# A change to a kernel

A Trainium2 kernel in raw Bass for eight cores. Each change is traced through the code before it is run; then its result is given, and at the end why.

## The inputs

The reference program's inputs, by name, type and shape, before any split over the cores:

~~~text
L0_attn_x: float32 [2, 1024, 128]
L0_attn_qkv_w: float32 [128, 384]
L0_attn_qkv_b: float32 [384]
L0_attn_w1w: float32 [128, 64]
L0_attn_w2w: float32 [128, 64]
L0_attn_r1w: float32 [128, 64]
L0_attn_r2w: float32 [128, 64]
L0_attn_memv_w: float32 [128, 128]
L0_attn_memv_b: float32 [128]
L0_attn_memg_w: float32 [128, 16]
L0_attn_memg_b: float32 [16]
L0_attn_mem_scale: float32 [16]
L0_attn_out_w: float32 [128, 128]
L0_attn_out_b: float32 [128]
L0_ffn_Wg: float32 [128, 8]
L0_ffn_W1: float32 [8, 128, 512]
L0_ffn_b1: float32 [8, 512]
L0_ffn_W2: float32 [8, 512, 128]
L0_ffn_b2: float32 [8, 128]
L1_attn_q_w: float32 [128, 128]
L1_attn_q_b: float32 [128]
L1_attn_k_w: float32 [128, 128]
L1_attn_k_b: float32 [128]
L1_attn_v_w: float32 [128, 128]
L1_attn_v_b: float32 [128]
L1_attn_o_w: float32 [128, 128]
L1_attn_o_b: float32 [128]
L1_ffn_ln1_g: float32 [128]
L1_ffn_ln1_b: float32 [128]
L1_ffn_Wqkv: float32 [128, 384]
L1_ffn_bqkv: float32 [384]
L1_ffn_Wo: float32 [128, 128]
L1_ffn_bo: float32 [128]
L1_ffn_ln2_g: float32 [128]
L1_ffn_ln2_b: float32 [128]
L1_ffn_gate_w: float32 [128, 8]
L1_ffn_W1: float32 [8, 128, 512]
L1_ffn_b1: float32 [8, 512]
L1_ffn_W2: float32 [8, 512, 128]
L1_ffn_b2: float32 [8, 128]
L1_ffn_rW1: float32 [128, 512]
L1_ffn_rb1: float32 [512]
L1_ffn_rW2: float32 [512, 128]
L1_ffn_rb2: float32 [128]
L1_ffn_coef_w: float32 [128, 2]
L1_ffn_coef_b: float32 [2]
~~~

## The kernel

This version passes the check below. Parts that the changes do not touch are left out, as marked.

~~~python
from contextlib import ExitStack
import numpy as np
import concourse.bass as bass
from concourse import mybir
ALU = mybir.AluOpType
ACT = mybir.ActivationFunctionType
AX_X = mybir.AxisListType.X
F32 = mybir.dt.float32
BF16 = mybir.dt.bfloat16
F32R = mybir.dt.float32r
P = 128
BATCH, SEQ, DIM = 2, 1024, 128
# ... lines 13 to 19 left out
EXPERTS, FFN = 8, 512
# ... lines 21 to 25 left out
ALL, OWN, QUARTER = range(NT), range(TB), range(TB, TB + QT)
# ... lines 27 to 36 left out
EPS = 1e-5
# ... lines 38 to 43 left out
WARM = 96
# ... lines 45 to 51 left out
VEC = {"f0_b1": 0, "f1_b1": 32, "rb1": 64, "a0_b": 68, "f1_b": 71, "ln1_g": 74, "ln1_b": 75, "ln2_g": 76,
       "ln2_b": 77, "a1_qb": 78, "a1_kb": 79}
# ... lines 54 to 58 left out
def quads(tiles):
    return [tiles[at:at + 4] for at in range(0, len(tiles), 4)]
def offsets(cols):
    out, at = {}, 0
# ... lines 63 to 73 left out
        self.kind = kind
# ... lines 75 to 77 left out
        self.normed = range(QUARTER.stop) if kind == "quarter" else self.key_tiles
        self.out_tiles = QUARTER if kind == "quarter" else self.key_tiles
# ... lines 80 to 121 left out
        last = self.jobs * self.H - 1
# ... lines 123 to 151 left out
        last = max(m for m, e in enumerate(events) if e[0] == "max")
# ... lines 153 to 165 left out
def build(nc, d, out):
    co, nconst = offsets(CONST_COLS)
    mo, nmask = offsets(MASK_COLS)
    CAUSAL, FULL, WINDOW, SHARE = (Mode(kind) for kind in ("causal", "full", "window", "quarter"))
    with ExitStack() as ctx:
        q_dram = nc.dram_tensor("q_stack_dram", (HEADS, ROWS, SEQ), BF16, kind="Internal").ap()
        k_dram = nc.dram_tensor("k_stack_dram", (HEADS, ROWS, PADDED), BF16, kind="Internal").ap()
        def sb(name, shape, dt=F32):
            return ctx.enter_context(nc.sbuf_tensor(name, shape, dt))
        def ps(name, shape):
            return ctx.enter_context(nc.psum_tensor(name, shape, F32))
        def sem(name):
            return ctx.enter_context(nc.semaphore(name))
        X = sb("X", [P, NT, DIM])
        LX = sb("LX", [P, NT, DIM])
        XN = sb("XN", [P, NT, DIM])
        XT = sb("XT", [P, BATCH, PADDED])
        stats = sb("stats", [P, NT, 6])
        mv = sb("mv", [P, NT, 2])
        spread = sb("spread", [P, NT, 2])
        rstd = sb("rstd", [P, NT, 2])
        const = sb("const", [P, nconst])
        nhalf = nmask - mo["later_key"][0]
# ... lines 189 to 192 left out
        halves = sb("halves", [P, 2, P + nhalf], BF16)
        vec_rows = sb("vec_rows", [P, P])
        vec = sb("vec", [P, P])
        b2_0 = sb("b2_0", [WARM, DIM])
        b2_1 = sb("b2_1", [WARM, DIM])
# ... lines 198 to 201 left out
        ident, identb = C("ident"), M("ident")
# ... lines 203 to 212 left out
        out_bias = sb("out_bias", [P, 3, DIM])
        mem_bias = sb("mem_bias", [P, MEM_W])
        a1_vb = sb("a1_vb", [P, DIM])
        vb_wide = sb("vb_wide", [P, 2, P])
        in_window = sb("in_window", [P, 2])
        gate_w = sb("gate_w", [P, EXPERTS + WARM])
        f0_gate, f1_gate = gate_w[:, 0:EXPERTS], gate_w[:, EXPERTS:2 * EXPERTS]
        coef_w = gate_w[:, 2 * EXPERTS:2 * EXPERTS + 2]
# ... lines 221 to 223 left out
        a1_raw = LX_all[:, 1536:2048].rearrange("p (a b) -> p a b", a=4)
        a1_w = sb("a1_w", [P, 4, DIM])
        W1 = [sb(f"W1_{k}", [P, FFN]) for k in range(2)]
        W2 = [sb(f"W2_{k}", [P, FC, DIM]) for k in range(2)]
# ... lines 228 to 234 stand in the diff
        pick2 = sb("pick2", [P, NT, EXPERTS])
# ... lines 236 to 240 left out
        coef = sb("coef", [P, EXPERTS + 1, NT])
        mem_tok = sb("mem_tok", [P, NT, MEM_W])
        memval = mem_tok[:, :, 0:DIM]
        memval_rows = mem_tok[0:WARM].rearrange("e t c -> e (t c)")
        coefT = memval_rows[0:EXPERTS + 1, :]
# ... lines 246 to 250 left out
        V = sb("V", [P, BATCH * HEADS, TB, DH])
# ... lines 252 to 259 left out
        ctx.enter_context(nc.sbuf_tensor("attention_or_experts", [P, 3 * NT * HEADS * LINE + NT * P], F32))
        VW = VW_all[:, 0:BATCH * HEADS * 2 * TB * DH].rearrange("p (b u d) -> p b u d", b=BATCH * HEADS, u=2 * TB)
# ... lines 262 to 272 left out
        negparts = sb("negparts", [P, 2 * PARTS * TB], BF16)
# ... lines 274 to 279 stand in the diff
        Lw, Lr, sq = (VW_all[:, k * n_line:(k + 1) * n_line].rearrange("p (t h c) -> p t h c", t=NT, h=HEADS)
# ... lines 281 to 299 left out
        pV, pU = ([pX[:, m * BLK:(m + 1) * BLK] for m in ms] for ms in (range(2), range(2, 6)))
# ... lines 301 to 307 stand in the diff
        vec_done = sem("vec_done")
        v_ready, v_free = sem("v_ready"), sem("v_free")
        s_ready, s_free = sem("s_ready"), sem("s_free")
        dve_step, pool_step = sem("dve_step"), sem("pool_step")
        var_ready, std_ready = sem("var_ready"), sem("std_ready")
        xn_ready, xt_ready = sem("xn_ready"), sem("xt_ready")
        gate_in, gate_exp = sem("gate_in"), sem("gate_exp")
        picks_ready, coef_ready, coefT_ready = sem("picks_ready"), sem("coef_ready"), sem("coefT_ready")
        w1_in, w2_in = ([sem(f"{name}_{k}") for k in range(2)] for name in ("w1_in", "w2_in"))
        h_ready, gelu_done = sem("h_ready"), sem("gelu_done")
        y_done, y_free = sem("y_done"), sem("y_free")
        bias1_ready = sem("bias1_ready")
# ... lines 320 to 336 left out
        bias_wide, out_bias_ready, biased = sem("bias_wide"), sem("out_bias_ready"), sem("biased")
# ... lines 338 to 346 left out
        LOADS = [
# ... lines 348 to 356 stand in the diff
            (vec_rows[68:71, :], d["L0_attn_qkv_b"].rearrange("(c p) -> c p", p=P)),
# ... lines 358 to 360 left out
            (vec_rows[76:77, :], d["L1_ffn_ln2_g"].unsqueeze(0)),
# ... lines 362 to 367 stand in the diff
            (out_bias[:, 1, :], rows_of("L1_ffn_bo", DIM)),
            (out_bias[:, 2, :], rows_of("L1_attn_o_b", DIM)),
# ... lines 370 to 387 left out
            (a1_raw[:, 0, :], d["L1_attn_q_w"]),
            (a1_raw[:, 1, :], d["L1_attn_k_w"]),
# ... lines 390 to 396 stand in the diff
            "full": dict(w=f1_qkv[:, :], wo=f1_out[:, :], qb=VEC["f1_b"], kb=VEC["f1_b"] + 1, ob=1),
            "window": dict(w=a1_w[:, 0:3, :].rearrange("p a b -> p (a b)"), wo=a1_w[:, 3, :], qb=VEC["a1_qb"],
# ... lines 399 to 404 stand in the diff
        def heads_of(t, mode):
# ... lines 406 to 410 left out
        def tiles_of(a, tiles):
            return a[:, tiles[0]:tiles[-1] + 1]
# ... lines 413 to 436 left out
        block = ctx.enter_context(nc.Block())
        @block.sync
        def _(sp):
            n = Count()
            for q, quad in enumerate(quads(ALL)):
                sp.dma_start(tiles_of(X, quad), tiles_of(x_tok, quad)).then_inc(x_loaded[q], 16)
# ... lines 443 to 454 stand in the diff
                    else:
                        first, second = d["L1_ffn_rW1"], d["L1_ffn_rW2"]
                    if n.w[k]:
                        sp.wait_ge(w1_split[k], n.w[k])
                    sp.dma_start(W1[k][:, :], first).then_inc(w1_in[k], 16)
                    if n.w[k]:
# ... lines 461 to 467 stand in the diff
                    if which:
                        return Kp, K_GROUPS, K_PART, KS, k_dram, b, PADDED
                    return Qp, Q_GROUPS, Q_PART, QS, q_dram, 1 if mode.kind == "quarter" else b, mode.QW
                def copy(j, which):
                    k = j % BUFFERS
                    parts, groups, _, dst, _, src, w = held(which, j)
# ... lines 474 to 513 left out
                for what, j, x in mode.schedule():
# ... lines 515 to 524 left out
                    elif what == "scores" and x == mode.H - 1 and j + BUFFERS < mode.jobs:
                        sp.wait_ge(st_ready, n.g + mode.H * (j + 1))
                        sp.wait_ge(parts_ready, n.parts + 2 * (2 * (j + BUFFERS) // HEADS) + 2)
# ... lines 528 to 531 left out
                for k in range(BUFFERS):
# ... lines 533 to 543 stand in the diff
                    stacks(arg)
                    experts(1, arg.out_tiles)
            sp.wait_ge(x_final, 1)
            sp.dma_start(out_tok, tiles_of(X, QUARTER)).then_inc(out_stored, 16)
            sp.wait_ge(out_stored, 16)
# ... lines 549 to 551 left out
            def link(ins):
                n.step += 1
                ins.then_inc(pool_step, 1)
                pool.wait_ge(pool_step, n.step)
# ... lines 556 to 651 left out
        def _(pe):
            n = Count()
            def v_bank():
                k = n.v
                n.v += 1
                pe.wait_ge(v_free, k + 1)
                return pV[k % 2]
            def s_bank():
                k = n.s
                n.s += 1
                pe.wait_ge(s_free, k + 1)
                return pO[k % 2][:, :]
            def turn4(src):
                bank = s_bank()
                for q, a in enumerate(src):
                    ins = pe.transpose(bank[:, q * P:(q + 1) * P], a, ident)
                ins.then_inc(s_ready, 1)
            def norm_turn(tiles):
                for quad in quads(tiles):
                    n.xn += 1
                    n.xt += 1
                    pe.wait_ge(xn_ready, n.xn)
# ... lines 674 to 688 stand in the diff
                    for which, pick in enumerate((pick1b, pick2b)):
                        bank = v_bank()
                        pe.matmul(bank[:, 0:len(tiles) * EXPERTS], M("before"),
                                  tiles_of(pick, tiles).rearrange("p t e -> p (t e)"),
                                  start=True, stop=False, skip_group_check=True)
# ... lines 694 to 704 left out
                        for m, (w, src, t, to) in enumerate(adds):
                            k = len(to)
                            ins = pe.matmul(bank[:, to[0] * EXPERTS:(to[-1] + 1) * EXPERTS].rearrange("p (t e) -> p t e", t=k),
# ... lines 708 to 730 stand in the diff
                    for m, (wp, xp) in enumerate(((0, 0), (0, 1), (1, 0))):
# ... lines 732 to 744 left out
            def first_up(tiles):
                pe.wait_ge(x_split, n.xs + 1)
                n.w[0] += 1
                pe.wait_ge(w1_split[0], n.w[0])
# ... lines 749 to 769 stand in the diff
                down(units[-1][0] % 2, n.u - 1, width)
                pe.wait_ge(y_free, n.u + 2)
            def project(mode):
# ... lines 773 to 813 left out
            def wide_bias():
                pe.wait_ge(bias_wide, 2)
                bank = v_bank()
                for m, wo in enumerate((a0_out, f1_out)):
                    ins = pe.matmul(bank[:, m * P:(m + 1) * P], vb_wide[:, m, :], wo[:, :], start=True, stop=True)
                ins.then_inc(v_ready, 1)
# ... lines 820 to 915 left out
            def attention(mode):
# ... lines 917 to 919 left out
                U, H = mode.U, mode.H
# ... lines 921 to 974 left out
            def out_proj(mode):
                a = ATTN_OF[mode.kind]
                if mode.kind == "causal":
                    pe.wait_ge(ao_ready, 1)
                for quad in quads(mode.out_tiles):
                    turn4([heads_of(t, mode).rearrange("p h d -> p (h d)") for t in quad])
                for quad in quads(mode.out_tiles):
                    n.aot += 1
                    pe.wait_ge(aot_ready, n.aot)
                    bank = v_bank()
# ... lines 985 to 1018 stand in the diff
            n = Count()
            act.sem_inc(s_free, 2)
            act.sem_inc(gelu_done, FC)
            act.wait_ge(first_loaded, 16 * FIRST)
            act.activation(masks[:, :], mask_in[:, :], ACT.Copy).then_inc(consts_done, 1)
            def s_take():
                k = n.s
                n.s += 1
# ... lines 1027 to 1038 stand in the diff
                        ins = act.activation(dst, bank, ACT.Copy)
                    else:
                        ins = act.activation(dst, bank, ACT.Identity, scale=vec[:, gb:gb + 1], bias=vec[:, gb + 1:gb + 2])
                    ins.then_inc(s_free, 1)
# ... lines 1043 to 1049 stand in the diff
                if layer:
# ... lines 1051 to 1067 stand in the diff
                    act.wait_ge(h_ready, FC * u + (c + 1))
# ... lines 1069 to 1085 stand in the diff
                a = ATTN_OF[mode.kind]
                for m, (which, b, at, width, _) in enumerate(mode.projections):
                    bias = a["kb"] if which else a["qb"]
                    act.wait_ge(v_ready, v0 + m + 1)
                    bank = pV[(v0 + m) % 2][:, 0:width]
                    act.activation(parts_of(which, b, at, width)[0], bank, ACT.Identity,
                                   bias=vec[:, bias:bias + 1]).then_inc(first_part, 1)
# ... lines 1093 to 1121 left out
            def attention(mode):
                H = mode.H
# ... lines 1124 to 1143 left out
            def out_proj(mode):
                for quad in quads(mode.out_tiles):
                    bank = s_take()
                    act.activation(AOT[:, quad[0] * P:(quad[-1] + 1) * P], bank[:, 0:len(quad) * P], ACT.Copy)\
                       .then_inc(s_free, 1)
                    act.wait_ge(s_free, n.s + 2)
                    act.sem_inc(aot_ready, 1)
            def memory():
                act.wait_ge(sig_in, 1)
                act.activation(gates[:, :, :], gates[:, :, :], ACT.Sigmoid).then_inc(sig_out, 1)
                for which in range(2):
                    act.wait_ge(norm_in, which + 1)
                    act.activation(norm[:, :, :], norm[:, :, :], ACT.Sqrt).then_inc(norm_out, 1)
# ... lines 1157 to 1176 stand in the diff
                    project(arg)
                    if arg is CAUSAL:
                        memory()
                    attention(arg)
                    if arg is CAUSAL:
                        memory_gate()
                    out_proj(arg)
                else:
                    norm_turn(arg.normed, VEC["ln1_g"], True)
                    project(arg)
                    attention(arg)
                    out_proj(arg)
                    norm_turn(arg.out_tiles, VEC["ln2_g"])
                    gate(1, arg.out_tiles)
                    experts(1, arg.out_tiles)
        @block.vector
        def _(dve):
            n = Count()
            def link(ins):
                n.step += 1
                ins.then_inc(dve_step, 1)
                dve.wait_ge(dve_step, n.step)
            def v_take():
                k = n.v
# ... lines 1201 to 1233 stand in the diff
                found, rank = tiles_of(g[2], tiles), tiles_of(s1[:, 11], tiles)
                link(dve.tensor_reduce(m, src, AX_X, ALU.max))
                link(dve.tensor_tensor(found, src, bc(m, EXPERTS), ALU.is_equal))
                link(dve.tensor_tensor(found, found, C("rank").unsqueeze(1).broadcast_to([P, len(tiles), EXPERTS]), ALU.mult))
# ... lines 1238 to 1248 stand in the diff
                both = bank[:, 0:len(seen) * step].rearrange("p (t e) -> p t e", t=len(seen))
# ... lines 1250 to 1259 left out
                coefs = coef[:, 0:EXPERTS, tiles[0]:tiles[-1] + 1].rearrange("p e t -> p t e")
# ... lines 1261 to 1274 left out
                else:
# ... lines 1276 to 1290 left out
                    for which, (pick, w) in enumerate(((pick1, w1), (pick2, w2))):
                        bank = v_take()
                        kept = tiles_of(g[2 + which], tiles)
                        dve.scalar_tensor_tensor(kept.rearrange("p t e -> p (t e)"), bank[:, 0:len(tiles) * EXPERTS],
                                                 float(CAPACITY), tiles_of(pick, tiles).rearrange("p t e -> p (t e)"),
                                                 ALU.is_lt, ALU.mult).then_inc(v_free, 1)
# ... lines 1297 to 1308 stand in the diff
                for r, t in enumerate(block):
                    ins = dve.scalar_tensor_tensor(X[:, t, :], pO[u % 2][:, r * P:(r + 1) * P], coef[:, e, t:t + 1],
                                                   X[:, t, :], ALU.mult, ALU.add)
                ins.then_inc(y_free, 1)
# ... lines 1313 to 1321 stand in the diff
                    link(dve.tensor_copy(XS[0][:, b, 0:w], x))
                    dve.tensor_tensor(XS[1][:, b, 0:w], x, XS[0][:, b, 0:w].bitcast(F32), ALU.subtract).then_inc(x_split, 1)
            def split_w1(k):
# ... lines 1325 to 1329 left out
                dve.tensor_tensor(W1S[k][1][:, :], W1[k][:, :], W1S[k][0][:, :].bitcast(F32), ALU.subtract).then_inc(w1_split[k], 1)
# ... lines 1331 to 1341 stand in the diff
                    for b, block in enumerate(blocks):
# ... lines 1343 to 1345 left out
                        elif not single and b == len(blocks) // 4 and e < last:
# ... lines 1347 to 1352 stand in the diff
                    bank = v_take()[:, 0:width]
# ... lines 1354 to 1356 left out
                    bias = a["kb"] if which else a["qb"]
# ... lines 1358 to 1445 left out
            def out_proj(mode):
                n.jobs += 1
                dve.wait_ge(biased, n.jobs)
                for quad in quads(mode.out_tiles):
                    bank = v_take()[:, 0:len(quad) * P]
                    x4, lx4, x1 = (tiles_of(a, quad).rearrange("p t c -> p (t c)") for a in (X, LX, XN))
                    if mode.kind in ("full", "quarter"):
                        dve.tensor_tensor(x1, bank, lx4, ALU.add).then_inc(v_free, 1)
                        dve.wait_ge(v_free, n.v + 2)
                        link(dve.scalar_tensor_tensor(x4, x1, 0.5, x4, ALU.mult, ALU.add))
                    else:
                        dve.tensor_tensor(x4, bank, x4, ALU.add).then_inc(v_free, 1)
                dve.wait_ge(v_free, n.v + 2)
# ... lines 1459 to 1483 left out
            def memory_gate():
                dve.wait_ge(mem_taken, 3 * NT)
                dve.sem_inc(sig_in, 1)
                dve.wait_ge(sig_out, 2)
                link(dve.tensor_tensor(score_in[:, :, :], score_in[:, :, :], gates[:, :, :], ALU.mult))
                link(dve.tensor_reduce(gated[:, :], score_in[:, :, :], AX_X, ALU.add))
                link(dve.tensor_scalar(gated[:, :], gated[:, :], 1.0 / HEADS, None, ALU.mult))
            def add_memory():
                for t in range(NT):
                    a = heads_of(t, CAUSAL)
                    ins = dve.scalar_tensor_tensor(a, memval[:, t, :].rearrange("p (h d) -> p h d", h=HEADS),
                                                   gated[:, t:t + 1], a, ALU.mult, ALU.add)
                link(ins)
                dve.sem_inc(ao_ready, 1)
            def select_quarter():
                mine = tiles_of(X, QUARTER)
                for q in range(SHARES):
                    theirs = X[:, q * QT:(q + 1) * QT, :]
                    pick = C("quarter")[:, q:q + 1]
                    if q == 0:
                        link(dve.tensor_scalar(mine, theirs, pick, None, ALU.mult))
                    else:
                        link(dve.scalar_tensor_tensor(mine, theirs, pick, mine, ALU.mult, ALU.add))
            dve.sem_inc(v_free, 2)
            dve.sem_inc(y_free, 2)
            dve.sem_inc(y_done, 2)
# ... lines 1510 to 1554 stand in the diff
        'L0_attn_out_b', 'L0_ffn_Wg', 'L0_ffn_W1', 'L0_ffn_b1', 'L0_ffn_W2', 'L0_ffn_b2', 'L1_attn_q_w', 'L1_attn_q_b',
# ... lines 1556 to 1560 left out
    at = np.arange(P)
# ... lines 1562 to 1613 left out
~~~

## The check

Each version is built for the chip and then run in the instruction-level simulator with its race detector on. The run must end, and the outputs must be finite and agree with the reference within bounds. A version can fail by a data race, a semaphore race, a deadlock, NaN or inf, wrong values, a read of memory that it has not written, or a refusal by the build. The simulator fills memory that was never written with NaN and refuses most reads of bytes that still belong to an earlier tile. The race detector takes semaphore waits and drains, with what follows from them, as order. Queue order serves between TensorE's matmuls and transposes, except in the row-tile case below; on another engine it does not order a compute instruction's write after an earlier compute instruction's read, whatever the distance. It also counts as data races, when nothing orders them, two engines on one PSUM bank and 32-partition quadrant, reads included; two matmuls from different row tiles of one tiling mode into one bank and quadrant; and two Pool instructions in which different Q7 cores both read or both write the same 16 partitions, the cores being counted from each operand's start partition. A wait on an engine's compute instruction covers its earlier compute instructions. Most reads of SBUF or PSUM bytes last written under another tensor's name are refused, padding included.

## Change 1, to the kernel above

~~~diff
--- before.py
+++ after.py
@@ -228,7 +228,6 @@
         bias1 = [sb(f"bias1_{k}", [P, FC]) for k in range(2)]
         hidden_all = sb("hidden", [P, 2, FC, BLK])
         hidden = [hidden_all[:, k] for k in range(2)]
-        halves_in = hidden_all[:, 0].rearrange("p c b -> p (c b)")[:, 0:2 * (P + nhalf)].rearrange("p (s f) -> p s f", s=2)
         logits = sb("logits", [P, NT, EXPERTS])
         g = [sb(f"gate_{k}", [P, NT, EXPERTS]) for k in range(4)]
         pick1 = sb("pick1", [P, NT, EXPERTS])
@@ -274,6 +273,7 @@
         max_rows = [sb(f"max_rows_{k}", [2 * PARTS * TB, P], BF16) for k in range(2)]
         rden = [sb(f"rden_{k}", [P, TB, 2]) for k in range(2)]
         AO = sb("AO", [P, TB, BATCH * HEADS, DH])
+        halves_in = AO[:, :, :, :].rearrange("p t h d -> p (t h d)")[:, 0:2 * (P + nhalf)].rearrange("p (s f) -> p s f", s=2)
         pts = hidden_all[:, :, :, :].rearrange("p k c b -> p (k c b)")\
             .rearrange("p (t g h c) -> p t g h c", t=NT, g=4, h=HEADS)
         n_line = NT * HEADS * LINE
@@ -301,7 +301,8 @@
         pP = [pX[:, 2 * m * BLK:2 * (m + 1) * BLK].rearrange("p (h f) -> p h f", h=2) for m in range(RING)]
         pO = [ps(f"pO_{k}", [P, BLK]) for k in range(2)]
         first_loaded = sem("first_loaded")
-        loaded = sem("loaded")
+        loaded, vec_loaded = sem("loaded"), sem("vec_loaded")
+        halves_done, a1_done = sem("halves_done"), sem("a1_done")
         x_loaded = [sem(f"x_loaded_{q}") for q in range(len(quads(ALL)))]
         set_up = sem("set_up")
         consts_done = sem("consts_done")
@@ -348,9 +349,6 @@
             (const[:, :], d["consts"][:, 0:nconst]),
             (mask_in[:, :], d["mask_consts"][:, 0:nmask]),
             (f0_gate, d["L0_ffn_Wg"]),
-            (f1_gate, d["L1_ffn_gate_w"]),
-            (coef_w, d["L1_ffn_coef_w"]),
-            (b2_0[0:EXPERTS, :], d["L0_ffn_b2"]),
             (vec_rows[0:32, :], d["L0_ffn_b1"].rearrange("e (c p) -> (e c) p", p=P)),
             (vec_rows[32:64, :], d["L1_ffn_b1"].rearrange("e (c p) -> (e c) p", p=P)),
             (vec_rows[64:68, :], d["L1_ffn_rb1"].rearrange("(c p) -> c p", p=P)),
@@ -362,6 +360,9 @@
             (vec_rows[77:78, :], d["L1_ffn_ln2_b"].unsqueeze(0)),
             (vec_rows[78:79, :], d["L1_attn_q_b"].unsqueeze(0)),
             (vec_rows[79:80, :], d["L1_attn_k_b"].unsqueeze(0)),
+            (f1_gate, d["L1_ffn_gate_w"]),
+            (coef_w, d["L1_ffn_coef_w"]),
+            (b2_0[0:EXPERTS, :], d["L0_ffn_b2"]),
             (b2_1[0:EXPERTS, :], d["L1_ffn_b2"]),
             (b2_1[EXPERTS:EXPERTS + 1, :], d["L1_ffn_rb2"].unsqueeze(0)),
             (out_bias[:, 0, :], rows_of("L0_attn_out_b", DIM)),
@@ -390,7 +391,7 @@
             (a1_raw[:, 2, :], d["L1_attn_v_w"]),
             (a1_raw[:, 3, :], d["L1_attn_o_w"]),
         ]
-        FIRST = 6
+        FIRST, VECTORS = 3, 14
         PLAN = [("moe", ALL), ("attn", CAUSAL), ("moe", OWN), ("l1", FULL), ("attn", WINDOW), ("l1", SHARE)]
         ATTN_OF = {
             "causal": dict(w=a0_qk[:, :], wo=a0_out[:, :], qb=VEC["a0_b"], kb=VEC["a0_b"] + 1, ob=0),
@@ -399,6 +400,15 @@
                            kb=VEC["a1_kb"], ob=2),
         }
         ATTN_OF["quarter"] = ATTN_OF["full"]
+        def SIDE(layer, tiles):
+            blocks = quads(tiles)
+            at = len(blocks)
+            out = {}
+            for q, quad in enumerate(blocks):
+                out[at + 2 * q], out[at + 2 * q + 1] = ("coefs", quad), ("b2", quad)
+            if tiles is ALL:
+                out[at + 2 * len(blocks)], out[at + 2 * len(blocks) + 2] = "a1", "bias"
+            return out
         def tile_cols(t, shift=0):
             at = WIN + t % TB * P + shift
             return XT[:, t // TB, at:at + P]
@@ -443,12 +453,13 @@
             sp.wait_ge(set_up, 1)
             for dst, src in LOADS[:FIRST]:
                 sp.dma_start(dst, src).then_inc(first_loaded, 16)
-            for dst, src in LOADS[FIRST:]:
-                sp.dma_start(dst, src).then_inc(loaded, 16)
-            def experts(layer, tiles):
+            for dst, src in LOADS[FIRST:VECTORS]:
+                sp.dma_start(dst, src).then_inc(vec_loaded, 16)
+            def experts(layer, tiles, since=0, until=None):
                 w1, w2 = d[f"L{layer}_ffn_W1"], d[f"L{layer}_ffn_W2"]
                 nblk = len(quads(tiles))
-                for e in range(EXPERTS + layer):
+                last = EXPERTS + layer if until is None else until
+                for e in range(since, last):
                     k = e % 2
                     if e < EXPERTS:
                         first, second = w1[e], w2[e]
@@ -461,7 +472,8 @@
                         sp.wait_ge(y_done, n.u + 2 + nblk * max(e - 1, 0))
                     sp.dma_start(W2[k][:, :, :], second.rearrange("(c p) o -> p c o", p=P)).then_inc(w2_in[k], 16)
                     n.w[k] += 1
-                n.u += nblk * (EXPERTS + layer)
+                if last == EXPERTS + layer:
+                    n.u += nblk * last
             def stacks(mode):
                 def held(which, j):
                     b = 2 * j // HEADS
@@ -533,11 +545,14 @@
                     sp.wait_ge(stack_in[k], 16 * n.loads[k])
                 for k in range(2):
                     sp.wait_ge(rows_in[k], 16 * n.rows[k])
+            experts(0, ALL, 0, 2)
+            for dst, src in LOADS[VECTORS:]:
+                sp.dma_start(dst, src).then_inc(loaded, 16)
             for kind, arg in PLAN:
                 if kind == "moe":
                     if arg is OWN:
                         sp.wait_ge(mem_taken, 3 * NT)
-                    experts(0, arg)
+                    experts(0, arg, 0 if arg is OWN else 2)
                 elif kind == "attn":
                     stacks(arg)
                 else:
@@ -674,15 +689,21 @@
                     turn4([XN[:, t, :] for t in quad])
             def wait_xt():
                 pe.wait_ge(xt_ready, n.xt)
-            def gate(layer, seen, tiles):
-                wait_xt()
+            def norm_gate(layer, seen, tiles):
                 bank = v_bank()
                 step, at = (LOGITS1, EXPERTS) if layer else (EXPERTS, 0)
-                for i, t in enumerate(seen):
-                    ins = pe.matmul(bank[:, i * step:i * step + WARM], tile_cols(t), gate_w[:, at:at + WARM], start=True, stop=True)
+                before, all_quads = n.xt, quads(seen)
+                for q in range(len(all_quads) + 1):
+                    if q < len(all_quads):
+                        norm_turn(all_quads[q])
+                    if q:
+                        pe.wait_ge(xt_ready, before + q)
+                        for t in all_quads[q - 1]:
+                            i = t - seen[0]
+                            ins = pe.matmul(bank[:, i * step:(i + 1) * step], tile_cols(t), gate_w[:, at:at + step],
+                                            start=True, stop=True, skip_group_check=True)
                 ins.then_inc(v_ready, 1)
-                if n.u:
-                    first_up(tiles)
+                first_up(tiles)
                 if not layer:
                     pe.wait_ge(picks_ready, n.picks + 1)
                     n.picks += 1
@@ -708,23 +729,20 @@
                                             w, src[:, t, :].unsqueeze(1).broadcast_to([P, k, EXPERTS]),
                                             start=False, stop=(m == len(adds) - 1), skip_group_check=True)
                         ins.then_inc(v_ready, 1)
-                ne = EXPERTS + (1 if layer else 0)
-                pe.wait_ge(coef_ready, n.coef + 1)
-                n.coef += 1
-                for quad in quads(tiles):
-                    bank = s_bank()
-                    for r, t in enumerate(quad):
-                        ins = pe.matmul(bank[0:ne, r * P:(r + 1) * P], coef[:, 0:ne, t], ident, start=True, stop=True)
-                    ins.then_inc(s_ready, 1)
-                b2 = b2_1 if layer else b2_0
-                for quad in quads(tiles):
-                    n.coefT += 1
-                    pe.wait_ge(coefT_ready, n.coefT)
-                    bank = v_bank()
-                    for r, t in enumerate(quad):
-                        ins = pe.matmul(bank[:, r * P:(r + 1) * P], memval_rows[:, t * P:(t + 1) * P], b2[:, :],
-                                        start=True, stop=True)
-                    ins.then_inc(v_ready, 1)
+            def turn_coefs(layer, quad):
+                ne = EXPERTS + layer
+                bank = v_bank()
+                for r, t in enumerate(quad):
+                    ins = pe.matmul(bank[0:ne, r * P:(r + 1) * P], coef[:, 0:ne, t], ident, start=True, stop=True)
+                ins.then_inc(v_ready, 1)
+            def add_b2(layer, quad):
+                n.coefT += 1
+                pe.wait_ge(coefT_ready, n.coefT)
+                bank = v_bank()
+                for r, t in enumerate(quad):
+                    ins = pe.matmul(bank[:, r * P:(r + 1) * P], memval_rows[:, t * P:(t + 1) * P], (b2_1 if layer else b2_0)[:, :],
+                                    start=True, stop=True)
+                ins.then_inc(v_ready, 1)
             def up(k, u, blk, w):
                 for c in range(FC):
                     pe.wait_ge(gelu_done, FC * u + (c + 1))
@@ -749,21 +767,36 @@
                 up(0, n.u, 0, len(quads(tiles)[0]) * P)
             def experts(layer, tiles):
                 pe.wait_ge(s_free, n.s + 2)
-                blocks, begun = quads(tiles), n.u > 0
+                blocks = quads(tiles)
                 units = [(e, b) for e in range(EXPERTS + layer) for b in range(len(blocks))]
                 width = len(blocks[0]) * P
                 for m, (e, b) in enumerate(units):
-                    if m or not begun:
+                    if m:
                         if e == 0:
                             pe.wait_ge(x_split, n.xs + b + 1)
                         if b == 0:
                             n.w[e % 2] += 1
                             pe.wait_ge(w1_split[e % 2], n.w[e % 2])
                         up(e % 2, n.u + m, b, width)
-                    if m:
                         k, first = units[m - 1][0] % 2, units[m - 1][1] == 0
                         n.w2[k] += first
                         down(k, n.u + m - 1, width)
+                    side = SIDE(layer, tiles).get(m)
+                    if side == "a1":
+                        turn_a1()
+                    elif side == "bias":
+                        wide_bias()
+                    elif side:
+                        what, quad = side
+                        if what == "coefs":
+                            if quad == blocks[0]:
+                                n.coef += 1
+                                pe.wait_ge(coef_ready, n.coef)
+                                if n.u == 0:
+                                    pe.wait_ge(loaded, 16 * len(LOADS[VECTORS:]))
+                            turn_coefs(layer, quad)
+                        else:
+                            add_b2(layer, quad)
                 n.u += len(units)
                 n.xs += len(blocks)
                 n.w2[units[-1][0] % 2] += len(blocks) == 1
@@ -985,34 +1018,34 @@
                     for r, t in enumerate(quad):
                         ins = pe.matmul(bank[:, r * P:(r + 1) * P], AOT[:, t * P:(t + 1) * P], a["wo"], start=True, stop=True)
                     ins.then_inc(v_ready, 1)
-            def turn_weights():
-                pe.wait_ge(loaded, 16 * len(LOADS[FIRST:]))
+            def turn_vectors():
+                pe.wait_ge(vec_loaded, 16 * (VECTORS - FIRST))
                 bank = s_bank()
                 pe.transpose(bank[:, 0:P], vec_rows[:, :], ident).then_inc(s_ready, 1)
-                turn4([a1_raw[:, q, :] for q in range(4)])
-                pe.wait_ge(vec_done, 2)
+            def turn_a1():
+                bank = v_bank()
+                for q in range(4):
+                    ins = pe.transpose(bank[:, q * P:(q + 1) * P], a1_raw[:, q, :], ident)
+                ins.then_inc(v_ready, 1)
             pe.wait_ge(first_loaded, 16 * FIRST)
             pe.wait_ge(set_up, 2)
             pe.wait_ge(consts_done, 1)
+            turn_vectors()
             for kind, arg in PLAN:
+                if kind == "moe":
+                    norm_gate(0, ALL, arg)
+                    experts(0, arg)
+                    continue
+                norm_turn(arg.normed)
                 if arg is CAUSAL:
-                    wide_bias()
-                norm_turn(ALL if kind == "moe" else arg.normed)
-                if kind == "moe":
-                    gate(0, ALL, arg)
-                    if n.u == 0:
-                        turn_weights()
-                    experts(0, arg)
-                elif kind == "attn":
-                    project(arg)
-                    attention(arg)
-                    out_proj(arg)
-                else:
-                    project(arg)
-                    attention(arg)
-                    out_proj(arg)
-                    norm_turn(arg.out_tiles)
-                    gate(1, arg.out_tiles, arg.out_tiles)
+                    pe.wait_ge(halves_done, 1)
+                elif arg is WINDOW:
+                    pe.wait_ge(a1_done, 1)
+                project(arg)
+                attention(arg)
+                out_proj(arg)
+                if kind == "l1":
+                    norm_gate(1, arg.out_tiles, arg.out_tiles)
                     experts(1, arg.out_tiles)
         @block.scalar
         def _(act):
@@ -1027,12 +1060,16 @@
                 act.wait_ge(s_ready, k + 1)
                 return pO[k % 2][:, :]
             def norm_turn(tiles, gb=None, twice=False):
-                for quad in quads(tiles):
+                def root(quad):
                     n.var += 1
                     act.wait_ge(var_ready, n.var)
                     held = tiles_of(spread, quad)[:, :, 0:1 + twice]
                     act.activation(held, held, ACT.Sqrt).then_inc(std_ready, 1)
-                for quad in quads(tiles):
+                all_quads = quads(tiles)
+                root(all_quads[0])
+                for q, quad in enumerate(all_quads):
+                    if q + 1 < len(all_quads):
+                        root(all_quads[q + 1])
                     bank = s_take()[:, 0:len(quad) * P]
                     dst = cols_of(quad)
                     if gb is None:
@@ -1043,7 +1080,6 @@
                     act.wait_ge(s_free, n.s + 2)
                     act.sem_inc(xt_ready, 1)
             def gate(layer, tiles):
-                ne = EXPERTS + (1 if layer else 0)
                 n.gate += 1
                 act.wait_ge(gate_in, n.gate)
                 act.activation(tiles_of(g[1], tiles), tiles_of(g[0], tiles), ACT.Exp).then_inc(gate_exp, 1)
@@ -1051,17 +1087,10 @@
                     n.gate += 1
                     act.wait_ge(gate_in, n.gate)
                     act.activation(tiles_of(coefe, tiles), tiles_of(coef2, tiles), ACT.Exp).then_inc(gate_exp, 1)
-                if n.u:
-                    act.preload_act_table(ACT.Gelu)
-                    n.bias1 += 1
-                    act.wait_ge(bias1_ready, n.bias1)
-                    gelus(n.u, len(quads(tiles)[0]) * P, 0)
-                for quad in quads(tiles):
-                    bank = s_take()
-                    act.activation(coefT[0:ne, quad[0] * P:(quad[-1] + 1) * P], bank[0:ne, 0:len(quad) * P], ACT.Copy)\
-                       .then_inc(s_free, 1)
-                    act.wait_ge(s_free, n.s + 2)
-                    act.sem_inc(coefT_ready, 1)
+                act.preload_act_table(ACT.Gelu)
+                n.bias1 += 1
+                act.wait_ge(bias1_ready, n.bias1)
+                gelus(n.u, len(quads(tiles)[0]) * P, 0)
             def gelus(u, w, k):
                 act.wait_ge(y_done, u + 1)
                 for c in range(FC):
@@ -1069,17 +1098,17 @@
                     act.activation(hidden[u % 2][:, c, 0:w], pU[c][:, 0:w], ACT.Gelu,
                                    bias=bias1[k][:, c:c + 1]).then_inc(gelu_done, 1)
             def experts(layer, tiles):
-                begun = n.u > 0
-                if not begun:
-                    act.preload_act_table(ACT.Gelu)
                 for e in range(EXPERTS + layer):
-                    if e or not begun:
+                    if e:
                         n.bias1 += 1
                         act.wait_ge(bias1_ready, n.bias1)
                     for b, block in enumerate(quads(tiles)):
-                        if e or b or not begun:
+                        if e or b:
                             gelus(n.u, len(block) * P, e % 2)
                         n.u += 1
+                        if n.u == 2 * len(quads(ALL)):
+                            act.wait_ge(loaded, 16 * len(LOADS[VECTORS:]))
+                            act.activation(halves[:, :, :], halves_in, ACT.Copy).then_inc(halves_done, 1)
             def project(mode):
                 v0 = projection_items[n.projections]
                 n.projections += 1
@@ -1157,20 +1186,14 @@
             def memory_gate():
                 act.wait_ge(sig_in, 2)
                 act.activation(score_in[:, :, :], score_in[:, :, :], ACT.Sigmoid).then_inc(sig_out, 1)
-            def turn_weights():
-                bank = s_take()
-                act.activation(vec[:, :], bank[:, 0:P], ACT.Copy).then_inc(s_free, 1)
-                bank = s_take()
-                act.activation(halves[:, :, :], halves_in, ACT.Copy)
-                act.activation(a1_w[:, :, :].rearrange("p a b -> p (a b)"), bank[:, :], ACT.Copy).then_inc(s_free, 1)
-                act.wait_ge(s_free, n.s + 2)
-                act.sem_inc(vec_done, 2)
+            bank = s_take()
+            act.activation(vec[:, :], bank[:, 0:P], ACT.Copy).then_inc(s_free, 1)
+            act.wait_ge(s_free, n.s + 2)
+            act.sem_inc(vec_done, 1)
             for kind, arg in PLAN:
                 if kind == "moe":
                     norm_turn(ALL)
                     gate(0, arg)
-                    if n.u == 0:
-                        turn_weights()
                     experts(0, arg)
                 elif kind == "attn":
                     norm_turn(arg.normed)
@@ -1201,33 +1224,33 @@
                 n.v += 1
                 dve.wait_ge(v_ready, k + 1)
                 return pV[k % 2]
+            def spreads(src, quad, twice):
+                for t in quad:
+                    ins = dve.bn_stats(stats[:, t, :], src[:, t, :])
+                link(ins)
+                for t in quad:
+                    ins = dve.bn_aggr(mv[:, t, :], stats[:, t, :])
+                link(ins)
+                var, held = tiles_of(mv, quad)[:, :, 1], tiles_of(spread, quad)
+                if twice:
+                    dve.tensor_scalar(held[:, :, 1], var, 1.0 + EPS, EPS * EPS, ALU.mult, ALU.add)
+                dve.tensor_scalar(held[:, :, 0], var, EPS, None, ALU.add).then_inc(var_ready, 1)
+            def normed(src, dst, quad, twice):
+                n.std += 1
+                dve.wait_ge(std_ready, n.std)
+                link(dve.reciprocal(tiles_of(rstd, quad)[:, :, 0:1 + twice], tiles_of(spread, quad)[:, :, 0:1 + twice]))
+                for t in quad:
+                    ins = dve.tensor_scalar(dst[:, t, :], src[:, t, :], mv[:, t, 0:1], rstd[:, t, twice:twice + 1],
+                                            ALU.subtract, ALU.mult)
+                ins.then_inc(xn_ready, 1)
             def layer_norm(src, dst, tiles, twice=False):
-                def spreads(quad):
-                    for t in quad:
-                        if n.u == 0 and t == quad[0]:
-                            dve.wait_ge(x_loaded[t // 4], 16)
-                        ins = dve.bn_stats(stats[:, t, :], src[:, t, :])
-                    link(ins)
-                    for t in quad:
-                        ins = dve.bn_aggr(mv[:, t, :], stats[:, t, :])
-                    link(ins)
-                    var, held = tiles_of(mv, quad)[:, :, 1], tiles_of(spread, quad)
-                    if twice:
-                        dve.tensor_scalar(held[:, :, 1], var, 1.0 + EPS, EPS * EPS, ALU.mult, ALU.add)
-                    dve.tensor_scalar(held[:, :, 0], var, EPS, None, ALU.add).then_inc(var_ready, 1)
-                def normed(quad):
-                    n.std += 1
-                    dve.wait_ge(std_ready, n.std)
-                    link(dve.reciprocal(tiles_of(rstd, quad)[:, :, 0:1 + twice], tiles_of(spread, quad)[:, :, 0:1 + twice]))
-                    for t in quad:
-                        ins = dve.tensor_scalar(dst[:, t, :], src[:, t, :], mv[:, t, 0:1], rstd[:, t, twice:twice + 1],
-                                                ALU.subtract, ALU.mult)
-                    ins.then_inc(xn_ready, 1)
                 for m, quad in enumerate(quads(tiles)):
-                    spreads(quad)
+                    if n.u == 0:
+                        dve.wait_ge(x_loaded[m], 16)
+                    spreads(src, quad, twice)
                     if m:
-                        normed(quads(tiles)[m - 1])
-                normed(quads(tiles)[-1])
+                        normed(src, dst, quads(tiles)[m - 1], twice)
+                normed(src, dst, quads(tiles)[-1], twice)
             def bc(ap, k):
                 return ap.unsqueeze(2).broadcast_to([P, ap.shape[1], k])
             def pick_largest(src, dst, m, tiles):
@@ -1238,11 +1261,13 @@
                 link(dve.tensor_reduce(rank, found, AX_X, ALU.max))
                 link(dve.tensor_tensor(dst, found, bc(rank, EXPERTS), ALU.is_equal))
             def gate(layer, seen, tiles):
-                if n.u:
-                    split_tokens(tiles, 0, 1)
-                    prepare(layer, 0)
                 if n.u == 0:
                     dve.wait_ge(first_loaded, 16 * FIRST)
+                    dve.wait_ge(vec_done, 1)
+                ahead = min(2, len(quads(tiles)))
+                split_tokens(tiles, 0, 1)
+                prepare(layer, 0)
+                split_tokens(tiles, 1, ahead)
                 bank = v_take()
                 m1, m2, z, rz, e2, g2, den, rden2, w1, w2 = (tiles_of(s1[:, q], seen) for q in range(10))
                 step = LOGITS1 if layer else EXPERTS
@@ -1297,12 +1322,35 @@
                         dve.wait_ge(v_free, n.v + 2)
                         link(dve.tensor_tensor(kept, kept, bc(w[:, 0:len(tiles)], EXPERTS), ALU.mult))
                     dve.tensor_tensor(coefs, tiles_of(g[2], tiles), tiles_of(g[3], tiles), ALU.add).then_inc(coef_ready, 1)
-                split_tokens(tiles, 1 if n.u else 0, len(quads(tiles)))
-                for quad in quads(tiles):
-                    bank = v_take()
-                    x4 = tiles_of(X, quad).rearrange("p t c -> p (t c)")
-                    dve.tensor_tensor(x4, bank[:, 0:len(quad) * P], x4, ALU.add).then_inc(v_free, 1)
+                split_tokens(tiles, ahead, len(quads(tiles)))
+                n.xt += len(quads(seen))
+            def take_coefs(layer, quad):
+                ne = EXPERTS + layer
+                bank = v_take()
+                dve.tensor_copy(coefT[0:ne, quad[0] * P:(quad[-1] + 1) * P], bank[0:ne, 0:len(quad) * P]).then_inc(v_free, 1)
                 dve.wait_ge(v_free, n.v + 2)
+                dve.sem_inc(coefT_ready, 1)
+            def take_b2(quad):
+                bank = v_take()
+                x4 = tiles_of(X, quad).rearrange("p t c -> p (t c)")
+                dve.wait_ge(y_free, n.u + 2)
+                dve.tensor_tensor(x4, bank[:, 0:len(quad) * P], x4, ALU.add).then_inc(v_free, 1)
+                dve.wait_ge(v_free, n.v + 2)
+            def take_a1():
+                bank = v_take()
+                dve.tensor_copy(a1_w[:, :, :].rearrange("p a b -> p (a b)"), bank[:, :]).then_inc(v_free, 1)
+                dve.wait_ge(v_free, n.v + 2)
+                dve.sem_inc(a1_done, 1)
+                dve.wait_ge(set_up, 3)
+                for m, which in enumerate(("a0_b", "f1_b")):
+                    at = VEC[which] + 2
+                    dve.tensor_scalar(vb_wide[:, m, :], ident, 0.0, vec[:, at:at + 1], ALU.mult, ALU.add).then_inc(bias_wide, 1)
+            def take_bias_rows():
+                bank = v_take()
+                biases = out_bias[:, 0:2, :].rearrange("p m c -> p (m c)")
+                dve.tensor_tensor(biases, bank[:, 0:2 * DIM], biases, ALU.add).then_inc(v_free, 1)
+                dve.wait_ge(v_free, n.v + 2)
+                dve.sem_inc(out_bias_ready, 1)
             def add_unit(u, block, e):
                 dve.wait_ge(y_done, u + 3)
                 dve.wait_ge(y_free, u + 2)
@@ -1313,9 +1361,8 @@
             def take_bias(k, at):
                 dve.tensor_scalar(bias1[k][:, :], vec[:, at:at + FC], 1.0, None, ALU.mult).then_inc(bias1_ready, 1)
             def split_tokens(tiles, first, stop):
-                if first == 0:
-                    n.xt += len(quads(tiles))
-                    dve.wait_ge(xt_ready, n.xt)
+                if stop > first:
+                    dve.wait_ge(xt_ready, n.xt + stop)
                 for b in range(first, stop):
                     block = quads(tiles)[b]
                     x, w = cols_of(block), len(block) * P
@@ -1331,11 +1378,10 @@
             def prepare(layer, e):
                 take_bias(e % 2, VEC["f1_b1" if layer else "f0_b1"] + FC * e)
                 split_w1(e % 2)
-            def experts(layer, tiles):
+            def experts(layer, tiles, twice=None):
                 blocks, last = quads(tiles), EXPERTS + layer - 1
                 single = len(blocks) == 1
-                if n.u == 0:
-                    prepare(layer, 0)
+                side = SIDE(layer, tiles)
                 if single:
                     prepare(layer, 1)
                 for e in range(last + 1):
@@ -1347,6 +1393,23 @@
                             prepare(layer, e + 1)
                         add_unit(n.u, block, e)
                         n.u += 1
+                        now = side.get(e * len(blocks) + b + 1)
+                        if now == "a1":
+                            take_a1()
+                        elif now == "bias":
+                            take_bias_rows()
+                        elif now and now[0] == "coefs":
+                            take_coefs(layer, now[1])
+                        elif now:
+                            take_b2(now[1])
+                        if e == last and twice is not None:
+                            dve.wait_ge(y_free, n.u + 2)
+                            spreads(X, block, twice)
+                            if b == len(blocks) - 2:
+                                for quad in blocks[:-1]:
+                                    normed(X, XN, quad, twice)
+                if twice is not None:
+                    normed(X, XN, blocks[-1], twice)
                 dve.wait_ge(y_free, n.u + 2)
             def project(mode):
                 for which, b, at, width, last in mode.projections:
@@ -1510,45 +1573,29 @@
             dve.sem_inc(o_free, 2)
             for kind, arg in PLAN:
                 if kind == "moe":
+                    if arg is ALL:
+                        layer_norm(X, XN, ALL)
+                    gate(0, ALL, arg)
+                    experts(0, arg, arg is OWN)
+                    continue
+                if arg is SHARE:
+                    select_quarter()
+                    layer_norm(X, XN, arg.normed, True)
+                n.xt += len(quads(arg.normed))
+                project(arg)
+                if arg is CAUSAL:
+                    memory()
+                attention(arg)
+                if arg is CAUSAL:
+                    memory_gate()
+                    add_memory()
+                out_proj(arg)
+                if arg is CAUSAL:
                     layer_norm(X, XN, ALL)
-                    n.xt += len(quads(ALL)) - len(quads(arg))
-                    gate(0, ALL, arg)
-                    if n.u == 0:
-                        dve.wait_ge(vec_done, 2)
-                        dve.wait_ge(set_up, 3)
-                        for m, which in enumerate(("a0_b", "f1_b")):
-                            at = VEC[which] + 2
-                            dve.tensor_scalar(vb_wide[:, m, :], ident, 0.0, vec[:, at:at + 1], ALU.mult, ALU.add)\
-                               .then_inc(bias_wide, 1)
-                    experts(0, arg)
-                elif kind == "attn":
-                    if arg is CAUSAL:
-                        bank = v_take()
-                        biases = out_bias[:, 0:2, :].rearrange("p m c -> p (m c)")
-                        dve.tensor_tensor(biases, bank[:, 0:2 * DIM], biases, ALU.add).then_inc(v_free, 1)
-                        dve.wait_ge(v_free, n.v + 2)
-                        dve.sem_inc(out_bias_ready, 1)
-                    layer_norm(X, XN, arg.normed)
-                    n.xt += len(quads(arg.normed))
-                    project(arg)
-                    if arg is CAUSAL:
-                        memory()
-                    attention(arg)
-                    if arg is CAUSAL:
-                        memory_gate()
-                        add_memory()
-                    out_proj(arg)
-                else:
-                    if arg is SHARE:
-                        select_quarter()
-                    layer_norm(X, XN, arg.normed, True)
-                    n.xt += len(quads(arg.normed))
-                    project(arg)
-                    attention(arg)
-                    out_proj(arg)
+                elif kind == "l1":
                     layer_norm(XN, XN, arg.out_tiles)
                     gate(1, arg.out_tiles, arg.out_tiles)
-                    experts(1, arg.out_tiles)
+                    experts(1, arg.out_tiles, None if arg is SHARE else False)
             dve.sem_inc(x_final, 1)
 _INS = ['L0_attn_x', 'L0_attn_qkv_w', 'L0_attn_qkv_b', 'L0_attn_w1w', 'L0_attn_w2w', 'L0_attn_r1w', 'L0_attn_r2w',
         'L0_attn_memv_w', 'L0_attn_memv_b', 'L0_attn_memg_w', 'L0_attn_memg_b', 'L0_attn_mem_scale', 'L0_attn_out_w',
~~~

### Trace

1. Hunks in order:
- `halves_in` moves from `hidden_all` to `AO`.
- New semaphores `vec_loaded`, `halves_done`, `a1_done`.
- `LOADS` is reordered, with `FIRST, VECTORS = 3, 14`.
- `SIDE` is a table of side jobs keyed by expert unit.
- SP: the vector loads, then `experts(0, ALL, 0, 2)`, then the remaining loads.
- PE: `norm_gate` mixes transposes with narrow gate matmuls. `turn_coefs`, `add_b2`, `turn_a1` and `wide_bias` run inside `experts`, in pV banks.
- PE main: `turn_vectors` comes first, with waits on `halves_done` and `a1_done`.
- ACT: `norm_turn` now takes each root one quad ahead instead of all roots first. The coefT copies are gone. The `halves` copy sits inside `experts`.
- DVE: `spreads`/`normed` are free functions. `gate` splits tokens early. There are `take_coefs`, `take_b2`, `take_a1`, `take_bias_rows`. `experts` gains `twice`, which fuses the next layer norm into the last expert.
- DVE main: the layer norms after the expert blocks are removed.

2. Load counts. The first three entries are const, mask_in, f0_gate. The vector rows then number 3 (0:32, 32:64, 64:68), 1 (68:71), three in left-out lines, then 76, 77, 78, 79: 11 in all. 3 + 11 = 14 = `VECTORS`. PE waits for `16 * (VECTORS - FIRST)` = 176 on `vec_loaded`, which is all of them. Layer 0 reads only `gate_w[:, 0:8]`, that is f0_gate, covered by `first_loaded`.

3. Is b2_0 read before it is loaded? `add_b2` first runs at unit 5, and unit 4 already holds `pe.wait_ge(loaded, 16 * len(LOADS[VECTORS:]))` under `n.u == 0`. `turn_a1` at unit 12 is later still. These reads are ordered.

4. `halves_in` in AO. AO's free size is TB * BATCH*HEADS * DH = 8 * 2 * 128 = 2048 floats, equal to `hidden_all[:, 0]` (4 * 512), so the slice fits as it did. ACT waits for `loaded` at n.u = 8 and copies. PE waits for `halves_done` before projecting CAUSAL, and the attention results that later fill AO hang on PE. No early overwrite shows in the printed lines.

5. First gate. DVE waits for `vec_done` 1, then `xt_ready` 0 + 1, splits quad 0, prepares expert 0, then waits for `xt_ready` 2. PE turns quads without needing anything more from DVE than `xn_ready`, already complete from `layer_norm(X, XN, ALL)`. In that unfused norm, `normed(2)` needs std 3, ACT takes root(2) after quad 0 is turned, and PE is free to turn it. It proceeds. `first_up` needs `x_split` 1 and `w1_split[0]` 1, both made before DVE's `v_take`. SP has issued W1_0 and W1_1 by then.

6. Side jobs for ALL: 4 blocks give coefs at 4, 6, 8, 10, b2 at 5, 7, 9, 11, a1 at 12, bias at 14. PE runs them after `down(m-1)`. DVE runs them after adding unit m-1, since its key is `e * 4 + b + 1`. Both sides take pV banks in the same order, and `coefT_ready` is raised one slot before its use. `take_b2` waits for `y_free` n.u + 2, which its own added units already supplied. Consistent.

7. The fused norm in `experts(0, ALL, False)`. `arg is OWN` is False for ALL, hence `twice is not None` holds. last = 7, blocks = 4. DVE at e = 7:
- b = 0 (unit 28): add, `spreads` → var +1.
- b = 1 (unit 29): add, `spreads` → var +2.
- b = 2 (unit 30): add, `spreads` → var +3. Then `b == len(blocks) - 2` is true, and `for quad in blocks[:-1]: normed(...)` runs three times, needing std +1, +2 and +3.
- b = 3 (unit 31): its add comes only after those three.

8. Can ACT give std +3 at that moment? ACT ends the gelus of unit 31, which need only PE's up and earlier y_done, and enters `norm_turn(arg.normed)` for CAUSAL. The order is `root(all_quads[0])`, then at q = 0 `root(all_quads[1])`, then `s_take()`, which does `act.wait_ge(s_ready, k + 1)`. `root(all_quads[2])` stands at q = 1, behind that take. So std stops at +2 until PE turns quad 0. The former version took every root first; that property is gone.

9. Can PE turn quad 0? `xn_ready` for quad 0 is given by the first `normed`. PE, however, must leave `experts` first, and the end of it is `down(units[-1][0] % 2, n.u - 1, width)` followed by `pe.wait_ge(y_free, n.u + 2)`. After `n.u += len(units)`, n.u = 32, so the wait is for 34. `y_free` starts at 2 by `dve.sem_inc(y_free, 2)` and rises once per added unit. With units 0 to 30 added it is 2 + 31 = 33. The missing increment is unit 31's, in `add_unit`, after DVE's third `normed`.

10. The cycle is: DVE at `dve.wait_ge(std_ready, n.std)` for quad 2 → ACT `root` of quad 2, behind `s_take` of quad 0 → PE transpose of quad 0, behind `y_free >= 34` → DVE `add_unit(31)`. Is there another source of any of these counts? `std_ready` is raised only in `root`, `y_free` only in `add_unit` plus the initial 2, and the printed `s_ready` producers are PE instructions in order. Is the count of CAUSAL quads four? The norm removed for it was over `arg.normed`, the fused one makes 4 quads, and NT = 16 from BATCH 2 and SEQ 1024. If it had fewer than three quads, ACT would make still fewer roots. The cycle stands.

11. For two blocks (OWN, FULL) the same code asks only `normed` of quad 0 at b = 0. ACT makes root(0) at once, so those calls do not close a cycle. Only the four-block call does.

12. Remaining places. `take_coefs` copies PSUM to SBUF as fp32 on DVE, which is legal. The DVE reads of memval in `add_memory` end with a `link` before coefT is written again. The narrow gate matmuls write disjoint columns in one bank, each a complete group of its own, so clearing written-bits harms nothing.

13. Weighing. The early phases show no failure in the printed lines, and the halt at the end of the first expert layer depends on no timing. Queue waits on an engine stop everything behind them, so every schedule should end there. The forecast is a deadlock among DVE, ACT and PE at the last expert of `experts(0, ALL)`.

Verdict before the run: it deadlocks (chance of passing: 3 in 100).

### Result

The version deadlocked.

~~~text
DeadlockException: Deadlock detected!
simulate(): machine quiescent with 23 timeline(s) still parked — deadlock:
  core 0 I-11606: parked on SemWait { wait: SyncWait { sync_type: semaphore, id: 114, ant_name: Some("s_ready"), wait_mode: sem_ge_imm, wait_value: Some(6), wait_reg: None }, receive_overhead_ns: 8 }
  core 0 I-137: parked on SemWait { wait: SyncWait { sync_type: semaphore, id: 141, ant_name: Some("parts_ready"), wait_mode: sem_ge_imm, wait_value: Some(1), wait_reg: None }, receive_overhead_ns: 0 }
  core 0 I-13919: parked on SemWait { wait: SyncWait { sync_type: semaphore, id: 119, ant_name: Some("std_ready"), wait_mode: sem_ge_imm, wait_value: Some(7), wait_reg: None }, receive_overhead_ns: 7 }
  core 0 I-2693: parked on SemWait { wait: SyncWait { sync_type: semaphore, id: 134, ant_name: Some("y_free"), wait_mode: sem_ge_imm, wait_value: Some(34), wait_reg: None }, receive_overhead_ns: 12 }
  core 0 I-885: parked on SemWait { wait: SyncWait { sync_type: semaphore, id: 120, ant_name: Some("xn_ready"), wait_mode: sem_ge_imm, wait_value: Some(8), wait_reg: None }, receive_overhead_ns: 35 }
[cut]
~~~

## Trying a fix

Steps 8 to 10 found it. `std_ready` 7 is the root of quad 2, `s_ready` 6 is ACT's take of quad 0, and `y_free` 34 is PE's wait at the end of `experts`. Only the two roots that precede the first take can be consumed before unit 31 is added.

~~~diff
--- before.py
+++ after.py
@@ -1407,8 +1407,9 @@
                             spreads(X, block, twice)
                             if b == len(blocks) - 2:
-                                for quad in blocks[:-1]:
+                                for quad in blocks[:min(2, len(blocks) - 1)]:
                                     normed(X, XN, quad, twice)
                 if twice is not None:
-                    normed(X, XN, blocks[-1], twice)
+                    for quad in blocks[min(2, len(blocks) - 1):]:
+                        normed(X, XN, quad, twice)
                 dve.wait_ge(y_free, n.u + 2)
             def project(mode):
~~~

DVE now needs only `std_ready` 5 and 6 before unit 31. Its add raises `y_free` to 34, PE turns quad 0, and ACT reaches the third root. All four spreads precede the third `normed`, so the fourth root is fed too. With two blocks the order is unchanged, and every count stays the same. The risk is a race in the later phases that the deadlock hid, mainly around the moved `halves_in` and code left out. Chance of passing: 76 in 100.

The patched version passed the check.

The pass confirms that the engines get past the last expert and that nothing the deadlock hid fails the check; it covers the simulator only, as the patched version was not run on a chip. The patch cures the fault. It gives up norming quad 2 before unit 31 is added; quads 0 and 1 keep that place. Issuing all four roots in ACT's `norm_turn` before its first `s_take()` is another place to mend.

## Why change 1 failed

Each engine's stream halts at an unmet wait, so a count that stands behind that wait cannot release it. The rule comes from the code; the Trainium skill's "Architecture — The Big Picture" gives each engine its own instruction stream, synchronized only through semaphores. Before the change, DVE began this norm only after `experts` had added every unit, and ACT took every root before its first `s_take()`; either order alone kept the cycle open.

On a chip. These waits have no other producer there either, so it should hang too (not run).

The trace in hindsight. Steps 7 to 10 decided it, and they hold, step 8 above all: only two roots precede the first `s_take()`. Step 2 took three left-out load lines as vector rows, which fits the `VEC` entries 71, 74 and 75. Steps 4 and 12 rest partly on left-out lines for AO and memval. The first expert block got as far as unit 30's add, so nothing in the first gate or the side jobs of steps 3, 5 and 6 blocks the engines. That their loads and values also pass the check is shown by the patched version, which keeps those parts.

To carry over. When part of one engine's norm is moved ahead of the last unit of a block, count how many results it demands there, and compare with how many the partner engine issues before its first wait on an engine that still needs that last unit.
